# A change to a kernel

A Trainium2 kernel in Tile. Each change is traced through the code before it is run; then its result is given, and at the end why.

## The inputs

The reference program's inputs, by name, type and shape:

~~~text
x: float32 [32, 64, 256]
cond_1024: float32 [32, 256]
L0_cond_W: float32 [256, 512]
L0_cond_b: float32 [256]
L0_cond_alpha: float32 [256]
L0_ffn_W_A: float32 [8, 64, 256]
L0_ffn_W_B: float32 [8, 512, 64]
L0_ffn_W_up: float32 [8, 512, 256]
L0_ffn_W_down: float32 [8, 256, 512]
L1_cond_Wx: float32 [256, 256]
L1_cond_Wh: float32 [256, 256]
L1_cond_b: float32 [256]
L1_ffn_w1: float32 [1024, 256]
L1_ffn_w2: float32 [256, 1024]
~~~

## The kernel

This version passes the check below.

~~~python
from contextlib import ExitStack
from itertools import chain
import concourse.bass as bass
import concourse.tile as tile
from concourse import mybir
from concourse._compat import with_exitstack
from concourse.masks import make_identity
F32 = mybir.dt.float32
BF = mybir.dt.bfloat16
I32 = mybir.dt.int32
U32 = mybir.dt.uint32
AF = mybir.ActivationFunctionType
ALU = mybir.AluOpType
AX = mybir.AxisListType
PSUM = bass.MemoryType.PSUM
DRAM = bass.MemoryType.DRAM
SP = mybir.EngineType.SP
PE, DVE = mybir.EngineType.PE, mybir.EngineType.DVE
ACT, POOL = mybir.EngineType.Activation, mybir.EngineType.Pool
P = 128
B, T, D = 32, 64, 256
KC = D // P
TB = 256
NB = B * T // TB
NS = TB // B
TT = TB // P
E, R, F = 8, 64, 512
FC = F // P
NTT = NB * TT
JT = B * T // P + 1
REG = (JT + 1) * P
NT = (2 * B * T - E) // P + E
DONE = [max(0, 2 * TB // P * (k + 1) - E + 1) for k in range(NB - 1)] + [NT]
FIRST2 = DONE[NB - 2] + 12
ROWS = E * REG
RW = D + 2
YROWS = 2 * B * T
USUAL = 36
G = 4
GW = P // G
WBC = F // 2
WAC = KC * P
STEP = 1.6
WARM = 0.22
SPARSE = 3
AHEAD = 3
WB = AHEAD + 2
XB = AHEAD + 4
HID = 1024
HC = HID // P
EPS = 1e-5
MAGIC = 1.5 * 2.0**23
@with_exitstack
def two_layer_kernel(
    ctx: ExitStack,
    tc: tile.TileContext,
    x_tok: bass.AP,
    x_t: bass.AP,
    cond_t: bass.AP,
    w_c: bass.AP,
    b_c: bass.AP,
    alpha: bass.AP,
    w_a: bass.AP,
    w_b: bass.AP,
    w_up: bass.AP,
    w_dn: bass.AP,
    w_x: bass.AP,
    w_h: bass.AP,
    b_h: bass.AP,
    w1: bass.AP,
    w2: bass.AP,
    out: bass.AP,
):
    nc = tc.nc
    const = ctx.enter_context(tc.tile_pool(name="const", bufs=1))
    keep = ctx.enter_context(tc.tile_pool(name="keep", bufs=1))
    blk = ctx.enter_context(tc.tile_pool(name="blk", bufs=3))
    work = ctx.enter_context(tc.tile_pool(name="work", bufs=3))
    small = ctx.enter_context(tc.tile_pool(name="small", bufs=4))
    wts_p = ctx.enter_context(tc.tile_pool(name="wts_p", bufs=WB))
    dram = ctx.enter_context(tc.tile_pool(name="dram", bufs=1, space=DRAM))
    ps_s = ctx.enter_context(tc.tile_pool(name="ps_s", bufs=2, space=PSUM))
    ps_g = ctx.enter_context(tc.tile_pool(name="ps_g", bufs=1, space=PSUM))
    ps_u = ctx.enter_context(tc.tile_pool(name="ps_u", bufs=1, space=PSUM))
    ps_m = ctx.enter_context(tc.tile_pool(name="ps_m", bufs=3, space=PSUM))
    def load(ap, tag, eng=None):
        t = const.tile(list(ap.shape), F32, tag=tag, name=tag)
        (eng or nc.sync).dma_start(out=t, in_=ap)
        return t
    def load_bias(ap, tag):
        t = const.tile([3 * 32, D], F32, tag=tag, name=tag)
        nc.vector.memset(t, 0.0)
        for i in range(3):
            nc.scalar.dma_start(out=t[32 * i : 32 * i + 1, :], in_=ap)
        return t
    xT = {}
    def load_xT(k):
        xT[k] = blk.tile([P, KC, TB], F32, tag="xT", name=f"xT{k}")
        nc.sync.dma_start(out=xT[k], in_=x_t[:, k])
    warm_in = const.tile([P, 512], BF, tag="warm_in", name="warm_in")
    nc.vector.memset(warm_in, 0.0)
    one_row = const.tile([1, B], F32, tag="one_row", name="one_row")
    nc.vector.memset(one_row, 1.0)
    bc1 = load(b_c, "bc1", nc.scalar)
    bc3 = load_bias(b_c, "bc")
    condT = load(cond_t, "condT", nc.scalar)
    al = load(alpha, "al", nc.scalar)
    bh_f = load_bias(b_h, "bh")
    wc = const.tile([P, 2 * KC, D], F32, tag="wc", name="wc")
    nc.sync.dma_start(out=wc[:, KC : 2 * KC], in_=w_c[:, KC : 2 * KC])
    load_xT(0)
    nc.sync.dma_start(out=wc[:, 0:KC], in_=w_c[:, 0:KC])
    def split3(t, tag):
        out3 = const.tile([3 * 32, D], BF, tag=f"{tag}3", name=f"{tag}3")
        part = small.tile([3 * 32, D], BF, tag="part3", name="part3", bufs=1)
        for i in range(3):
            rows = slice(32 * i, 32 * (i + 1))
            nc.vector.tensor_copy(part, t)
            nc.vector.tensor_copy(out3[rows, :], part[rows, :])
            if i < 2:
                nc.vector.tensor_tensor(t, t, part, ALU.subtract)
        return out3
    ones3 = const.tile([3 * 32, TB], BF, tag="ones3", name="ones3")
    nc.vector.memset(ones3, 1.0)
    bc3 = split3(bc3, "bc")
    leak1 = const.tile([P, KC], F32, tag="leak1", name="leak1")
    nc.vector.tensor_scalar(leak1, al, -1.0, 1.0, ALU.mult, ALU.add)
    leak = const.tile([P, KC, B], F32, tag="leak", name="leak")
    nc.vector.tensor_copy(leak, leak1.unsqueeze(2).to_broadcast([P, KC, B]))
    load_xT(1)
    wa = load(w_a, "wa")
    wx, wh, w1f, w2f, bh3 = [None] * 5
    ident = const.tile([P, P], F32, tag="ident", name="ident")
    make_identity(nc, ident)
    ident_b = const.tile([P, P], BF, tag="identb", name="ident_b")
    nc.vector.tensor_copy(ident_b, ident)
    ones = const.tile([P, TB], F32, tag="ones", name="ones")
    nc.gpsimd.memset(ones, 1.0)
    ones_b = const.tile([P, P], BF, tag="onesb", name="ones_b")
    nc.gpsimd.memset(ones_b, 1.0)
    before_f = const.tile([P, P], F32, tag="before_f", name="before_f")
    nc.gpsimd.affine_select(
        out=before_f, in_=ones[:, 0:P], pattern=[[1, P]], compare_op=ALU.is_gt,
        fill=0.0, base=0, channel_multiplier=-1,
    )
    before = const.tile([P, P], BF, tag="before", name="before")
    nc.vector.tensor_copy(before, before_f)
    half = const.tile([P, TT, 2], F32, tag="half", name="half")
    nc.gpsimd.memset(half, 0.5)
    eid = const.tile([P, E], F32, tag="eid", name="eid")
    ebase = const.tile([P, E], F32, tag="ebase", name="ebase")
    jno = const.tile([P, JT, E], F32, tag="jno", name="jno")
    pno = const.tile([P, 1], F32, tag="pno", name="pno")
    ungiven = keep.tile([P, JT, E], F32, tag="ungiven", name="ungiven")
    htok = keep.tile([P, NTT, 2, RW], F32, tag="htok", name="htok")
    zrow = keep.tile([P, RW], F32, tag="zrow", name="zrow")
    def more_constants():
        nc.gpsimd.iota(eid, [[1, E]], channel_multiplier=0, allow_small_or_imprecise_dtypes=True)
        nc.gpsimd.iota(ebase, [[REG, E]], channel_multiplier=0, allow_small_or_imprecise_dtypes=True)
        nc.gpsimd.iota(
            jno, [[1, JT], [0, E]], channel_multiplier=0, allow_small_or_imprecise_dtypes=True
        )
        nc.gpsimd.iota(
            pno, [[0, 1]], channel_multiplier=1, allow_small_or_imprecise_dtypes=True
        )
        nc.gpsimd.memset(ungiven, 1.0)
        nc.gpsimd.iota(
            htok[:, :, :, D].bitcast(I32), [[P, NTT], [B * T, 2]], channel_multiplier=1
        )
        nc.gpsimd.memset(zrow, 0.0)
        nc.gpsimd.iota(
            zrow[:, D : D + 1].bitcast(I32), [[0, 1]], base=YROWS, channel_multiplier=0
        )
    magic = const.tile([P, 1], F32, tag="magic", name="magic")
    nc.gpsimd.memset(magic, MAGIC)
    xg_rows = dram.tile([ROWS, RW], F32, tag="xg_rows", name="xg_rows")
    yd_rows = dram.tile([YROWS, D], F32, tag="yd_rows", name="yd_rows")
    w_ab = dram.tile([E, P, WBC + WAC], F32, tag="w_ab", name="w_ab")
    spare = []
    def rest():
        nonlocal wx, wh, w1f, w2f, bh3
        more_constants()
        spare.append(nc.sync.dma_start(out=xg_rows[JT * P : (JT + 1) * P, :], in_=zrow))
        for par in range(2):
            for h in range(2):
                nc.sync.dma_start(
                    out=w_ab[par::2, h * R : (h + 1) * R, 0:WBC].rearrange("q r f -> r q f"),
                    in_=w_b[par * R : (par + 1) * R, :, h * WBC : (h + 1) * WBC],
                )
        for kc in range(KC):
            for h in range(2):
                c0 = WBC + kc * P + h * R
                nc.sync.dma_start(
                    out=w_ab[:, :, c0 : c0 + R].rearrange("e p r -> p e r"),
                    in_=wa[:, kc, :].rearrange("p (e r) -> p e r", e=E),
                )
        wx = load(w_x, "wx")
        wh = load(w_h, "wh")
        bh3 = split3(bh_f, "bh")
        w1f = load(w1, "w1f")
        w2f = load(w2.rearrange("p (k a) d -> p k (a d)", k=KC), "w2f")
    hs, hs2 = {}, {}
    def prefill(pst, w, w0, bias3, src):
        for c in range(KC):
            cols = slice(c * P, (c + 1) * P)
            nc.tensor.matmul(
                pst[:, c, :], bias3[:, cols], ones3,
                start=(c == 0), stop=False, skip_group_check=True,
            )
            for kc in range(KC):
                nc.tensor.matmul(
                    pst[:, c, :], w[:, w0 + kc, cols], src[:, kc, :],
                    start=False, stop=(kc == KC - 1), skip_group_check=True,
                )
                yield 0.55
    def recur(pst, w, hp, t):
        s = slice(t * B, (t + 1) * B)
        for c in range(KC):
            for kc in range(KC):
                for j in range(G):
                    f = c * P + j * GW
                    last = nc.tensor.matmul(
                        pst[j * GW : (j + 1) * GW, c, s], w[:, kc, f : f + GW], hp[:, kc, :],
                        start=False, stop=(kc == KC - 1), skip_group_check=True,
                    )
        return last.ins
    def warm(us):
        if us > 0.1:
            idle = ps_m.tile([P, 512], F32, tag="m", name="idle")
            for _ in range(max(1, round(us / WARM))):
                nc.tensor.matmul(idle, warm_in[:, 0:P], warm_in, start=True, stop=True)
    ps1, gate = {}, []
    def pre1(k):
        ps1[k] = ps_s.tile([P, KC, TB], F32, tag="s1", name=f"s1_{k}")
        yield from prefill(ps1[k], wc, KC, bc3, xT[k])
    def pre1_first():
        ps1[0] = ps_s.tile([P, KC, TB], F32, tag="s1", name="s1_0")
        for a, b in ((0, 1), (1, 3), (3, NS)):
            s = slice(a * B, b * B)
            for c in range(KC):
                cols = slice(c * P, (c + 1) * P)
                nc.tensor.matmul(
                    ps1[0][:, c, s],
                    bc3[:, cols] if a else bc1[:, cols], ones3[:, s] if a else one_row,
                    start=(c == 0 and a == 0), stop=False, skip_group_check=True,
                )
                for kc in range(KC):
                    nc.tensor.matmul(
                        ps1[0][:, c, s], wc[:, KC + kc, cols], xT[0][:, kc, s],
                        start=False, stop=(kc == KC - 1), skip_group_check=True,
                    )
            yield 1.5
    def step1(k, t):
        if t == 0:
            hs[k] = blk.tile([P, KC, TB], F32, tag="hs", name=f"hs{k}")
        s = slice(t * B, (t + 1) * B)
        if t:
            hp = hs[k][:, :, (t - 1) * B : t * B]
        else:
            hp = hs[k - 1][:, :, TB - B : TB] if k else condT
        v = small.tile([P, KC, B], F32, tag="v", name="v")
        nc.vector.tensor_tensor(v, hp, leak, ALU.mult)
        last = recur(ps1[k], wc, hp, t)
        g = small.tile([P, KC, B], F32, tag="g", name="g")
        gate[:] = [nc.scalar.activation(g, ps1[k][:, :, s], AF.Sigmoid)]
        gz = small.tile([P, KC, B], F32, tag="gz", name="gz")
        nc.vector.tensor_tensor(gz, g, xT[k][:, :, s], ALU.mult)
        pre = small.tile([P, KC, B], F32, tag="pre", name="pre")
        nc.vector.tensor_tensor(pre, gz, v, ALU.add)
        nc.scalar.activation(hs[k][:, :, s], pre, AF.Tanh)
        return last
    def after(ins, others, why):
        for other in others:
            tc.add_manual_dep(
                ins.ins, other.ins.name,
                mybir.DependencyInfo(mybir.DependencyClass.Sync, mybir.DependencyReason.DATA),
                reason=why,
            )
    taken = keep.tile([P, E], BF, tag="taken", name="taken")
    nc.gpsimd.memset(taken, 0.0)
    scatters, fetches, zeros = [], [], []
    sc = {}
    def score(k, tt):
        if tt == 0:
            sc[k] = small.tile([P, TT, E], F32, tag="sc", name="sc")
        cols = slice(tt * P, (tt + 1) * P)
        pg = ps_m.tile([P, E * R], F32, tag="m", name="pg")
        for kc in range(KC):
            nc.tensor.matmul(
                pg, hs[k][:, kc, cols], wa[:, kc, :],
                start=(kc == 0), stop=(kc == KC - 1),
            )
            if kc == 0:
                yield 0.9
        sq = work.tile([P, E, R], F32, tag="sq", name="sq", bufs=2)
        nc.scalar.activation(sq, pg.rearrange("p (e r) -> p e r", e=E), AF.Square)
        nc.vector.tensor_reduce(sc[k][:, tt, :], sq, AX.X, ALU.add)
        yield 0.9
    def turn_rows(k, tt):
        pt = ps_m.tile([P, D], F32, tag="m", name="pth")
        cols = slice(tt * P, (tt + 1) * P)
        for c in range(KC):
            nc.tensor.transpose(pt[:, c * P : (c + 1) * P], hs[k][:, c, cols], ident)
        nc.scalar.activation(
            htok[:, k * TT + tt, :, 0:D], pt.unsqueeze(1).to_broadcast([P, 2, D]), AF.Copy
        )
    def place(k):
        top = small.tile([P, TT, E], F32, tag="top", name="top")
        best = small.tile([P, TT, E], U32, tag="best", name="best")
        for tt in range(TT):
            nc.vector.max(top[:, tt, :], sc[k][:, tt, :])
            nc.vector.max_index(best[:, tt, :], top[:, tt, :], sc[k][:, tt, :])
        root = small.tile([P, TT, 2], F32, tag="root", name="root")
        nc.gpsimd.tensor_tensor(root, top[:, :, 0:2], half, ALU.pow)
        dif = small.tile([P, TT, 2], F32, tag="dif", name="dif")
        for i in range(2):
            nc.gpsimd.tensor_tensor(dif[:, :, i], root[:, :, i], root[:, :, 1 - i], ALU.subtract)
        bestf = small.tile([P, TT * 2], F32, tag="bestf", name="bestf")
        nc.vector.tensor_copy(bestf.rearrange("p (t i) -> p t i", t=TT), best[:, :, 0:2])
        sel = small.tile([P, TT * 2, E], F32, tag="sel", name="sel")
        nc.vector.tensor_tensor(
            sel, eid.unsqueeze(1).to_broadcast([P, TT * 2, E]),
            bestf.unsqueeze(2).to_broadcast([P, TT * 2, E]), ALU.is_equal,
        )
        both = small.tile([P, TT, E], BF, tag="both", name="both")
        sel4 = sel.rearrange("p (t i) e -> p t i e", t=TT)
        nc.vector.tensor_tensor(both, sel4[:, :, 0, :], sel4[:, :, 1, :], ALU.add)
        for tt in range(TT):
            turn_rows(k, tt)
        yield 0.9
        pr = ps_m.tile([P, TT, E], F32, tag="m", name="prk")
        for tt in range(TT):
            nc.tensor.matmul(pr[:, tt, :], ones_b, taken, start=True, stop=False)
            for u in range(tt):
                nc.tensor.matmul(pr[:, tt, :], ones_b, both[:, u, :], start=False, stop=False)
            nc.tensor.matmul(pr[:, tt, :], before, both[:, tt, :], start=False, stop=True)
        for tt in range(TT):
            nc.vector.tensor_tensor(taken, taken, both[:, tt, :], ALU.add)
        row = small.tile([P, TT, E], F32, tag="row", name="row")
        nc.vector.tensor_tensor(row, pr, ebase.unsqueeze(1).to_broadcast([P, TT, E]), ALU.add)
        mine = small.tile([P, TT * 2, E], F32, tag="mine", name="mine")
        mine4 = mine.rearrange("p (t i) e -> p t i e", t=TT)
        for i in range(2):
            nc.vector.tensor_tensor(mine4[:, :, i, :], sel4[:, :, i, :], row, ALU.mult)
        slot = small.tile([P, TT * 2], I32, tag="slot", name="slot")
        slot_f = small.tile([P, TT * 2], F32, tag="slot_f", name="slot_f")
        nc.vector.tensor_reduce(slot_f, mine, AX.X, ALU.add)
        nc.vector.tensor_copy(slot, slot_f)
        nc.scalar.activation(htok[:, k * TT : (k + 1) * TT, :, D + 1], dif, AF.Sigmoid)
        yield 0.8
        for tt in range(TT):
            for i in range(2):
                j = tt * 2 + i
                scatter(k, htok[:, k * TT + tt, i, :], slot[:, j : j + 1])
                yield 0.0
    def scatter(k, rows, slot):
        s = nc.gpsimd.indirect_dma_start(
            out=xg_rows[:, :],
            out_offset=bass.IndirectOffsetOnAxis(ap=slot, axis=0),
            in_=rows, in_offset=None, bounds_check=E * REG - 1, oob_is_err=True,
        )
        for _, other in scatters + [(k, z) for z in spare]:
            tc.declare_no_dep(s.ins, other.ins, reason="rows of their own")
        for k0, other in fetches:
            if k0 < k:
                tc.declare_no_dep(s.ins, other.ins, reason="tiles that were full before")
        after(s, gate, "a step's products are done")
        scatters.append((k, s))
    tables, first, ready, needed = {}, [], [0], []
    behind = []
    def make_table(k):
        m = DONE[k] - ready[0]
        if not m:
            return
        pc = ps_m.tile([P, E], F32, tag="m", name="pc")
        nc.tensor.matmul(pc, ones_b, taken, start=True, stop=True)
        last = k == NB - 1
        if last:
            write_zeros(pc)
        te = small.tile([P, E], F32, tag="te", name="te")
        up = 0.5 - 0.5 / P
        nc.vector.tensor_scalar(te, pc, 1.0 / P, up if last else -up, ALU.mult, ALU.add)
        nc.vector.tensor_scalar(te, te, MAGIC, -MAGIC, ALU.add, ALU.add)
        av = small.tile([P, JT, E], F32, tag="av", name="av", bufs=2)
        nc.vector.tensor_tensor(av, jno, te.unsqueeze(1).to_broadcast([P, JT, E]), ALU.is_lt)
        nc.vector.tensor_tensor(av, av, ungiven, ALU.mult)
        nth = small.tile([P, JT * E], F32, tag="nth", name="nth", bufs=2)
        avf = av.rearrange("p j e -> p (j e)")
        nc.vector.tensor_tensor_scan(nth, ones[:, 0 : JT * E], avf, 0.0, ALU.mult, ALU.add)
        past = small.tile([P, JT * E], F32, tag="past", name="past", bufs=2)
        nc.vector.tensor_scalar(past, nth, pno, None, ALU.is_le)
        at = small.tile([P, 1], F32, tag="at", name="at")
        nc.vector.tensor_reduce(at, past, AX.X, ALU.add)
        j = small.tile([P, 1], F32, tag="j", name="j")
        nc.vector.tensor_scalar(j, at, 1.0 / E, -0.5 + 0.5 / E, ALU.mult, ALU.add)
        nc.vector.tensor_scalar(j, j, MAGIC, -MAGIC, ALU.add, ALU.add)
        tab = small.tile([P, 2], F32, tag="tab", name="tab")
        nc.vector.scalar_tensor_tensor(tab[:, 0:1], j, -float(E), at, ALU.mult, ALU.add)
        nc.vector.tensor_scalar(j, j, float(P), None, ALU.mult)
        nc.vector.scalar_tensor_tensor(
            tab[:, 1:2], tab[:, 0:1], float(REG), j, ALU.mult, ALU.add
        )
        if last:
            total = small.tile([1, 1], F32, tag="total", name="total", bufs=1)
            nc.vector.tensor_reduce(total, te[0:1, :], AX.X, ALU.add)
            needed.append(keep.tile([1, 1], I32, tag="needed", name="needed"))
            nc.vector.tensor_copy(needed[0], total)
        tables[k] = keep.tile([P, 2], I32, tag=f"table{k}", name=f"table{k}")
        nc.vector.tensor_copy(tables[k], tab)
        if not last:
            nc.vector.scalar_tensor_tensor(avf, nth, float(m), avf, ALU.is_le, ALU.mult)
            nc.vector.tensor_tensor(ungiven, ungiven, av, ALU.subtract)
        first.extend((k, j) for j in range(m))
        ready[0] = DONE[k]
    def write_zeros(counts):
        zslot = small.tile([1, E], I32, tag="zslot", name="zslot", bufs=1)
        nc.vector.tensor_tensor(zslot, counts[0:1, :], ebase[0:1, :], ALU.add)
        for e in range(E):
            r_e = nc.values_load(
                zslot[0:1, e : e + 1], [SP], min_val=e * REG, max_val=e * REG + B * T,
                skip_runtime_bounds_check_because="a count of at most all tokens",
            )
            z = nc.sync.dma_start(out=xg_rows[bass.ds(r_e, P), :], in_=zrow)
            for other in [x for _, x in scatters + fetches] + behind + spare:
                tc.declare_no_dep(z.ins, other.ins, reason="rows nobody had so far")
            behind.append(z)
    wab, wue, wde, xg, xgT, ghT, aT, ys = {}, {}, {}, {}, {}, {}, {}, {}
    def t_load(i):
        k, j = first[i]
        e_i = nc.values_load(
            tables[k][j : j + 1, 0:1], [SP], min_val=0, max_val=E - 1,
            skip_runtime_bounds_check_because="a remainder of a division by E",
        )
        r_i = nc.values_load(
            tables[k][j : j + 1, 1:2], [SP], min_val=0, max_val=ROWS - P,
            skip_runtime_bounds_check_because="tiles start in a region or in the spare one",
        )
        xg[i] = wts_p.tile([P, RW], F32, tag="xg", name=f"xg{i}", bufs=XB)
        f = nc.sync.dma_start(out=xg[i], in_=xg_rows[bass.ds(r_i, P), :])
        for k0, other in scatters:
            if k0 > k:
                tc.declare_no_dep(f.ins, other.ins, reason="a tile that was full before")
        if k < NB - 1:
            for other in behind + spare:
                tc.declare_no_dep(f.ins, other.ins, reason="a tile that was full before")
        after(f, [other for k0, other in scatters if k0 <= k], "its rows")
        if k == NB - 1:
            after(f, behind + spare, "rows of zeros")
        fetches.append((k, f))
        wab[i] = wts_p.tile([P, WBC + WAC], F32, tag="wab", name=f"wab{i}")
        nc.sync.dma_start(out=wab[i], in_=w_ab[bass.ds(e_i, 1)].rearrange("o p c -> (o p) c"))
        wue[i] = wts_p.tile([P, KC, F], F32, tag="wue", name=f"wue{i}")
        nc.sync.dma_start(out=wue[i], in_=w_up[:, bass.ds(e_i, 1)].rearrange("p o k f -> p (o k) f"))
        wde[i] = wts_p.tile([P, FC, D], F32, tag="wde", name=f"wde{i}")
        nc.sync.dma_start(out=wde[i], in_=w_dn[:, bass.ds(e_i, 1)].rearrange("p o c d -> p (o c) d"))
    def t_turn(i):
        pt = ps_m.tile([P, KC, P], F32, tag="m", name="ptx")
        for c in range(KC):
            nc.tensor.transpose(pt[:, c, :], xg[i][:, c * P : (c + 1) * P], ident)
        xgT[i] = work.tile([P, KC, P], F32, tag="xgT", name=f"xgT{i}")
        nc.vector.tensor_copy(xgT[i], pt)
    def t_gh(i):
        pt = ps_m.tile([P, P], F32, tag="m", name="pgh")
        for kc in range(KC):
            nc.tensor.matmul(
                pt, wab[i][:, WBC + kc * P : WBC + (kc + 1) * P], xgT[i][:, kc, :],
                start=(kc == 0), stop=(kc == KC - 1),
            )
        ghT[i] = work.tile([P, P], F32, tag="ghT", name=f"ghT{i}")
        nc.vector.tensor_copy(ghT[i], pt)
    sls, stores, early = {}, [], []
    def t_g(i):
        g = ps_g.tile([P, 2, F], F32, tag="g", name="g")
        for j in range(FC // 2):
            for h in range(2):
                rows = slice(h * R, (h + 1) * R)
                nc.tensor.matmul(
                    g[:, h, j * P : (j + 1) * P],
                    wab[i][rows, j * P : (j + 1) * P], ghT[i][rows, :],
                    start=True, stop=True,
                )
        gv = g[:, :, 0 : 2 * P]
        sg = work.tile([P, 2, 2 * P], F32, tag="sg", name="sg", bufs=2)
        nc.scalar.activation(sg, gv, AF.Sigmoid)
        sls[i] = work.tile([P, 2, 2 * P], F32, tag="sl", name="sl", bufs=2)
        nc.vector.tensor_tensor(sls[i], sg, gv, ALU.mult)
    def t_up(i):
        u = ps_u.tile([P, FC, P], F32, tag="u", name="u")
        for f in range(FC):
            for kc in range(KC):
                nc.tensor.matmul(
                    u[:, f, :], wue[i][:, kc, f * P : (f + 1) * P], xgT[i][:, kc, :],
                    start=(kc == 0), stop=(kc == KC - 1),
                )
            if f == 1:
                yield
        aT[i] = work.tile([P, FC, P], F32, tag="a", name=f"a{i}", bufs=2)
        nc.vector.tensor_tensor(
            aT[i], sls[i].rearrange("p h (j c) -> p (h j) c", c=P), u, ALU.mult
        )
    def t_down(i):
        y = ps_m.tile([P, D], F32, tag="m", name="y")
        for f in range(FC):
            nc.tensor.matmul(
                y, aT[i][:, f, :], wde[i][:, f, :],
                start=(f == 0), stop=(f == FC - 1),
            )
            if f == 1:
                yield
        ys[i] = work.tile([P, D], F32, tag="ys", name=f"ys{i}")
        nc.scalar.activation(ys[i], y, AF.Identity, scale=xg[i][:, D + 1 : D + 2])
        s = nc.gpsimd.indirect_dma_start(
            out=yd_rows[:, :],
            out_offset=bass.IndirectOffsetOnAxis(ap=xg[i][:, D : D + 1].bitcast(I32), axis=0),
            in_=ys[i][:, :], in_offset=None, bounds_check=YROWS - 1, oob_is_err=False,
        )
        for other in stores:
            tc.declare_no_dep(s.ins, other.ins, reason="rows of their own")
        if i >= FIRST2:
            for other in early:
                tc.declare_no_dep(s.ins, other.ins, reason="not of scan 2's first block")
        stores.append(s)
    def tiles(lo, hi):
        loaded = lo
        for j in range(lo - 2, hi + 1):
            while ready[0] < min(j + 3, hi):
                yield None
            while loaded < min(j + 1 + AHEAD, ready[0], hi):
                t_load(loaded)
                loaded += 1
            if lo <= j < hi:
                t_g(j)
                yield 0.7
                for _ in t_up(j):
                    yield 0.9
                yield 0.9
            if lo <= j + 1 < hi:
                t_gh(j + 1)
            if lo <= j + 2 < hi:
                t_turn(j + 2)
            yield 0.9
            if lo <= j - 1:
                for _ in t_down(j - 1):
                    yield 0.9
                yield 0.9
    acc, yk = {}, {}
    def fetch(k):
        acc[k] = wts_p.tile([P, TT, D], F32, tag="wab", name=f"acc{k}")
        nc.sync.dma_start(out=acc[k], in_=x_tok[:, k])
        yk[k] = wts_p.tile([P, 2, TT, D], F32, tag="wde", name=f"yk{k}")
        for i in range(2):
            r0 = i * B * T + k * TB
            f = nc.sync.dma_start(
                out=yk[k][:, i], in_=yd_rows[r0 : r0 + TB, :].rearrange("(t p) d -> p t d", p=P)
            )
            after(f, stores, "the products")
            if k == 0:
                early.append(f)
    def combine(k):
        for i in range(2):
            nc.vector.tensor_tensor(acc[k], acc[k], yk[k][:, i], ALU.add)
    ps2 = {}
    xn, pre2 = {}, {}
    def x_turn(k):
        xn[k] = work.tile([P, KC, TB], F32, tag="xn", name="xn", bufs=2)
        pt = ps_m.tile([P, KC, TB], F32, tag="m", name="pt")
        for c in range(KC):
            for tt in range(TT):
                nc.tensor.transpose(
                    pt[:, c, tt * P : (tt + 1) * P], acc[k][:, tt, c * P : (c + 1) * P], ident
                )
        nc.scalar.activation(xn[k], pt, AF.Copy)
    def x_mm(k, i):
        if i == 0:
            ps2[k] = ps_s.tile([P, KC, TB], F32, tag="s1", name=f"s2_{k}")
            pre2[k] = prefill(ps2[k], wx, 0, bh3, xn[k])
        next(pre2[k], None)
    def step2(k, t):
        if t == 0:
            hs2[k] = blk.tile([P, KC, TB], F32, tag="hs", name=f"hs2_{k}")
        s = slice(t * B, (t + 1) * B)
        if t:
            hp = hs2[k][:, :, (t - 1) * B : t * B]
        else:
            hp = hs2[k - 1][:, :, TB - B : TB] if k else condT
        recur(ps2[k], wh, hp, t)
        nc.scalar.activation(hs2[k][:, :, s], ps2[k][:, :, s], AF.Tanh)
    wq, ws_ = {}, {}
    def quant_w(name, src):
        n1, n2 = src.shape[1], src.shape[2]
        part = small.tile([P, 1], F32, tag="part", name="part")
        nc.vector.tensor_reduce(part, src, AX.XY, ALU.add, apply_absolute_value=True)
        pm = ps_m.tile([P, 1], F32, tag="m", name="pm")
        nc.tensor.matmul(pm, ones[:, 0:P], part, start=True, stop=True)
        s = const.tile([P, 1], F32, tag=f"s_{name}", name=f"s_{name}")
        nc.vector.tensor_scalar(s, pm, 1.0 / (P * n1 * n2), EPS, ALU.mult, ALU.max)
        inv = small.tile([P, 1], F32, tag="inv", name="inv")
        nc.vector.reciprocal(inv, s)
        q = const.tile([P, n1, n2], BF, tag=f"q_{name}", name=f"q_{name}")
        wq[name] = q if name == "w1" else q.rearrange("p k (a d) -> p (k a) d", d=D)
        ws_[name] = s
        yield
        nc.vector.tensor_scalar(src, src, inv, 1.0, ALU.mult, ALU.min)
        yield
        nc.vector.tensor_scalar(src, src, -1.0, MAGIC, ALU.max, ALU.add)
        yield
        nc.vector.tensor_scalar(q, src, -MAGIC, None, ALU.add)
        yield
    def scales(am, s_w, tag):
        n = am.shape[1]
        nc.vector.tensor_scalar(am, am, EPS, None, ALU.max)
        sc = small.tile([P, n], F32, tag=f"qs{tag}", name="qs")
        nc.vector.reciprocal(sc, am)
        nc.vector.tensor_scalar(sc, sc, 127.0, None, ALU.mult)
        dq = small.tile([P, n], F32, tag=f"dq{tag}", name="dq")
        nc.vector.tensor_scalar(dq, am, 1.0 / 127.0, s_w, ALU.mult, ALU.mult)
        return sc, dq
    def integers(r, src, sc, tag):
        n = src.shape[-1]
        nc.scalar.activation(r, src, AF.Identity, bias=magic, scale=sc)
        q = work.tile([P, n], BF, tag=f"q{tag}", name="q", bufs=2)
        nc.vector.tensor_scalar(q, r, -MAGIC, 127.0, ALU.add, ALU.min)
        return q
    h1, dq1, q1, q1T, q2, dq2, am2, q2T = {}, {}, {}, {}, {}, {}, {}, {}
    def a_in(k):
        ph = ps_m.tile([P, TT, D], F32, tag="m", name="ph")
        for tt in range(TT):
            for c in range(KC):
                nc.tensor.transpose(
                    ph[:, tt, c * P : (c + 1) * P], hs2[k][:, c, tt * P : (tt + 1) * P], ident
                )
        am = small.tile([P, TT], F32, tag="ama", name="am")
        nc.vector.tensor_reduce(am, ph, AX.X, ALU.max, apply_absolute_value=True)
        sc, dq1[k] = scales(am, ws_["w1"], "a")
        r = work.tile([P, TT, D], F32, tag="ra", name="r", bufs=1)
        q1[k] = [integers(r[:, tt], ph[:, tt], sc[:, tt : tt + 1], "a") for tt in range(TT)]
    def a_turn(k):
        pt = ps_m.tile([P, TT, KC, P], BF, tag="m", name="ptb")
        for tt in range(TT):
            for c in range(KC):
                nc.tensor.transpose(pt[:, tt, c, :], q1[k][tt][:, c * P : (c + 1) * P], ident_b)
        q1T[k] = work.tile([P, TT, KC, P], BF, tag="qTa", name="qT", bufs=2)
        nc.vector.tensor_scalar(q1T[k], pt, -128.0, None, ALU.max)
    def a_mm(k, tt, o):
        if o == 0:
            h1[k, tt] = wts_p.tile([P, HID], F32, tag="wue", name="h1")
            pm1[0] = ps_g.tile([P, HID // 512, 512], F32, tag="g", name="pm1")
        cols = slice(o * 512, (o + 1) * 512)
        for kc in range(KC):
            nc.tensor.matmul(
                pm1[0][:, o, :], q1T[k][:, tt, kc, :], wq["w1"][:, kc, cols],
                start=(kc == 0), stop=(kc == KC - 1),
            )
        nc.scalar.activation(
            h1[k, tt][:, cols], pm1[0][:, o, :], AF.Gelu, scale=dq1[k][:, tt : tt + 1]
        )
    pm1 = [None]
    def b_max(k, tt):
        am2[k, tt] = small.tile([P, 1], F32, tag="amb", name="am")
        nc.vector.tensor_reduce(
            am2[k, tt], h1[k, tt], AX.X, ALU.max, apply_absolute_value=True
        )
    def b_int(k, tt):
        sc, dq2[k, tt] = scales(am2[k, tt], ws_["w2"], "b")
        q2[k, tt] = integers(h1[k, tt], h1[k, tt], sc, "b")
    def b_turn(k, tt):
        pt = ps_m.tile([P, HC, P], BF, tag="m", name="ptb")
        for c in range(HC):
            nc.tensor.transpose(pt[:, c, :], q2[k, tt][:, c * P : (c + 1) * P], ident_b)
        q2T[k, tt] = work.tile([P, HC, P], BF, tag="qTb", name="qT", bufs=2)
        nc.vector.tensor_scalar(q2T[k, tt], pt, -128.0, None, ALU.max)
    def b_mm(k, tt):
        po = ps_u.tile([P, D], F32, tag="u", name="po")
        for c in range(HC):
            nc.tensor.matmul(
                po, q2T[k, tt][:, c, :], wq["w2"][:, c, :],
                start=(c == 0), stop=(c == HC - 1),
            )
        o = work.tile([P, D], F32, tag="o", name="o")
        nc.vector.scalar_tensor_tensor(o, po, dq2[k, tt], acc[k][:, tt, :], ALU.mult, ALU.add)
        r0 = k * TB + tt * P
        nc.sync.dma_start(out=out[r0 : r0 + P, :], in_=o)
    def run(*gens):
        for g in gens:
            for _ in g:
                pass
    def pull(g, cost):
        while cost > 0:
            c = next(g, None)
            if c is None:
                break
            cost -= c
        return cost
    tile_s = tiles(0, USUAL)
    first_pre = pre1_first()
    warm(3.4)
    next(first_pre)
    firsts = {}
    for k in range(SPARSE):
        load_xT(k + 2)
        firsts[k] = score(k, 0)
        late = score(k - 1, 1) if k else iter(())
        placing = place(k - 1) if k else iter(())
        ahead = pre1(k + 1)
        work_of = [[late], [late], [placing], [placing, ahead], [ahead, placing],
                   [firsts[k], placing], [firsts[k], placing], [ahead, ahead, placing]]
        if k == 0:
            work_of = [[first_pre], [first_pre], [ahead], [ahead], [ahead],
                       [firsts[0]], [firsts[0]], [ahead]]
        for t in range(NS):
            last = step1(k, t)
            with tc.issue_after(last):
                left = 1.1 - sum(next(g, 0.0) for g in work_of[t])
                warm(left)
            if k == 0 and t == 1:
                rest()
        run(firsts[k], late, placing, ahead)
        if k:
            make_table(k - 1)
    for k in range(SPARSE, NB + 1):
        if k + 2 < NB:
            load_xT(k + 2)
        late, placing = score(k - 1, 1), place(k - 1)
        ahead = pre1(k + 1) if k + 1 < NB else iter(())
        if k < NB:
            firsts[k] = score(k, 0)
        else:
            gate.clear()
        for t in range(NS):
            left = STEP
            if k < NB:
                step1(k, t)
            left -= next(late if t < 2 else placing, 0.0)
            if k < NB and 4 <= t < 6:
                left -= next(firsts[k])
            if t % 2:
                left -= 0.5 - pull(ahead, 0.5)
            pull(tile_s, left)
        run(placing, *([firsts[k]] if k < NB else []))
        make_table(k - 1)
    def slowly(*gens):
        for g in gens:
            for _ in g:
                for _ in range(8):
                    yield
    quants = slowly(quant_w("w1", w1f), quant_w("w2", w2f))
    early_2 = wanted = None
    for _ in tile_s:
        next(quants, None)
        if len(stores) == FIRST2 and not early:
            fetch(0)
        if len(stores) == FIRST2 + 1 and wanted is None:
            wanted = nc.values_load(
                needed[0], [PE, DVE, ACT, POOL, SP], min_val=0, max_val=NT,
                skip_runtime_bounds_check_because="the tables' tiles",
            )
        if len(stores) == FIRST2 + 2 and early_2 is None:
            combine(0)
            x_turn(0)
            early_2 = [(x_mm, 0, i) for i in range(2 * KC)]
        elif early_2:
            what, *rest = early_2.pop(0)
            what(*rest)
    for what, *rest in early_2:
        what(*rest)
    run(quants)
    with tc.If(wanted > USUAL):
        run(tiles(USUAL, NT))
    BESIDE = [
        [(b_int, -2, 1), (a_in, -1)],
        [(b_turn, -2, 0), (x_turn, 1)],
        [(a_turn, -1), (b_mm, -2, 0)],
        [(a_mm, -1, 0, 0), (b_turn, -2, 1), (x_mm, 1, 0)],
        [(a_mm, -1, 0, 1), (x_mm, 1, 1)],
        [(a_mm, -1, 1, 0), (b_mm, -2, 1), (b_max, -1, 0)],
        [(a_mm, -1, 1, 1), (x_mm, 1, 2), (b_int, -1, 0)],
        [(x_mm, 1, 3), (b_max, -1, 1), (combine, 2)],
    ]
    fetch(1)
    for k in range(NB + 2):
        if k + 2 < NB:
            fetch(k + 2)
        for t in range(NS):
            if k < NB:
                step2(k, t)
            for what, off, *rest in BESIDE[t] if k else ([(combine, 2)] if t == 7 else []):
                if 0 <= k + off < NB:
                    what(k + off, *rest)
        if k == 0:
            combine(1)
            x_turn(1)
            for i in range(2 * KC):
                x_mm(1, i)
def _layouts(i):
    def split(a, n):
        return a.reshape(n, P, *a.shape[1:]).swapaxes(0, 1)
    xs = i["x"].transpose(1, 0, 2).reshape(B * T, D)
    return {
        "x_tok": xs.reshape(NB, TT, P, D).transpose(2, 0, 1, 3),
        "x_t": xs.reshape(NB, TB, KC, P).transpose(3, 0, 2, 1),
        "cond_t": split(i["cond_1024"].T, KC),
        "w_c": split(i["L0_cond_W"].T, 2 * KC),
        "b_c": i["L0_cond_b"].reshape(1, D),
        "alpha": i["L0_cond_alpha"].reshape(KC, P).T,
        "w_a": split(i["L0_ffn_W_A"].reshape(E * R, D).T, KC),
        "w_b": i["L0_ffn_W_B"].reshape(E // 2, 2, F, R).transpose(1, 3, 0, 2).reshape(P, E // 2, F),
        "w_up": i["L0_ffn_W_up"].reshape(E, F, KC, P).transpose(3, 0, 2, 1),
        "w_dn": i["L0_ffn_W_down"].reshape(E, D, FC, P).transpose(3, 0, 2, 1),
        "w_x": split(i["L1_cond_Wx"], KC),
        "w_h": split(i["L1_cond_Wh"], KC),
        "b_h": i["L1_cond_b"].reshape(1, D),
        "w1": split(i["L1_ffn_w1"].T, KC),
        "w2": split(i["L1_ffn_w2"].T, HC),
    }
def kernel(**inputs):
    import numpy as _np
    import concourse.bacc as _bacc
    import concourse.tile as _tile
    from concourse.bass_utils import run_bass_kernel_spmd as _run
    nc = _bacc.Bacc("TRN2", target_bir_lowering=False, num_devices=1)
    arrays, args = {}, []
    for name, a in _layouts({k: _np.asarray(v) for k, v in inputs.items()}).items():
        a = _np.ascontiguousarray(a)
        arrays[f"in_{name}_dram"] = a
        args.append(nc.dram_tensor(f"in_{name}_dram", a.shape, F32, kind="ExternalInput").ap())
    args.append(nc.dram_tensor("out_dram", (B * T, D), F32, kind="ExternalOutput").ap())
    with _tile.TileContext(nc) as tc:
        two_layer_kernel(tc, *args)
    r = _run(nc, [arrays], core_ids=[0])
    got = r.results[0]["out_dram"]
    return _np.ascontiguousarray(got.reshape(T, B, D).transpose(1, 0, 2))
~~~

## The check

Each version is built for the chip and then run in the instruction-level simulator with its race detector on. The run must end, and the outputs must be finite and agree with the reference within bounds. A version can fail by a data race, a semaphore race, a deadlock, NaN or inf, wrong values, a read of memory that it has not written, or a refusal by the build. The simulator fills memory that was never written with NaN and refuses most reads of bytes that still belong to an earlier tile. Tile gives a tile its slot at its first write; tiles of one tag take their slots in the order in which the code first writes them, while other ready work may be reordered; a deadlock over slots is found when the kernel is built. The race detector takes semaphore waits and drains, with what follows from them, as order. Queue order serves between TensorE's matmuls and transposes, except in the row-tile case below; on another engine it does not order a compute instruction's write after an earlier compute instruction's read, whatever the distance. It also counts as data races, when nothing orders them, two engines on one PSUM bank and 32-partition quadrant, reads included; two matmuls from different row tiles of one tiling mode into one bank and quadrant; and two Pool instructions in which different Q7 cores both read or both write the same 16 partitions, the cores being counted from each operand's start partition. A wait on an engine's compute instruction covers its earlier compute instructions. Most reads of SBUF or PSUM bytes last written under another tensor's name are refused, padding included.

## Change 1, to the kernel above

~~~diff
--- before.py
+++ after.py
@@ -35,7 +35,7 @@
 ROWS = E * REG
 RW = D + 2
 YROWS = 2 * B * T
-USUAL = 36
+USUAL = 35
 G = 4
 GW = P // G
 WBC = F // 2
@@ -520,12 +520,13 @@
             for other in early:
                 tc.declare_no_dep(s.ins, other.ins, reason="not of scan 2's first block")
         stores.append(s)
-    def tiles(lo, hi):
+    def tiles(lo, hi, begun=0):
         loaded = lo
+        some = hi + begun
         for j in range(lo - 2, hi + 1):
-            while ready[0] < min(j + 3, hi):
+            while ready[0] < min(j + 3, some):
                 yield None
-            while loaded < min(j + 1 + AHEAD, ready[0], hi):
+            while loaded < min(j + 1 + AHEAD, ready[0], some):
                 t_load(loaded)
                 loaded += 1
             if lo <= j < hi:
@@ -534,9 +535,9 @@
                 for _ in t_up(j):
                     yield 0.9
                 yield 0.9
-            if lo <= j + 1 < hi:
+            if lo <= j + 1 < some:
                 t_gh(j + 1)
-            if lo <= j + 2 < hi:
+            if lo <= j + 2 < some:
                 t_turn(j + 2)
             yield 0.9
             if lo <= j - 1:
@@ -691,7 +692,7 @@
                 break
             cost -= c
         return cost
-    tile_s = tiles(0, USUAL)
+    tile_s = tiles(0, USUAL, 1)
     first_pre = pre1_first()
     warm(3.4)
     next(first_pre)
@@ -749,12 +750,12 @@
         next(quants, None)
         if len(stores) == FIRST2 and not early:
             fetch(0)
-        if len(stores) == FIRST2 + 1 and wanted is None:
+        if len(stores) == FIRST2 and wanted is None:
             wanted = nc.values_load(
                 needed[0], [PE, DVE, ACT, POOL, SP], min_val=0, max_val=NT,
                 skip_runtime_bounds_check_because="the tables' tiles",
             )
-        if len(stores) == FIRST2 + 2 and early_2 is None:
+        if len(stores) == FIRST2 + 1 and early_2 is None:
             combine(0)
             x_turn(0)
             early_2 = [(x_mm, 0, i) for i in range(2 * KC)]
@@ -765,7 +766,10 @@
         what(*rest)
     run(quants)
     with tc.If(wanted > USUAL):
-        run(tiles(USUAL, NT))
+        t_g(USUAL)
+        run(t_up(USUAL), t_down(USUAL))
+    with tc.If(wanted > USUAL + 1):
+        run(tiles(USUAL + 1, NT))
     BESIDE = [
         [(b_int, -2, 1), (a_in, -1)],
         [(b_turn, -2, 0), (x_turn, 1)],
~~~

### Trace

1. The hunks in order.
 - `USUAL = 35`: the bound of the unconditional tiles, 36 before.
 - `tiles(lo, hi, begun=0)` with `some = hi + begun`: readiness and loading run to `some` (tags xg, wab, wue, wde).
 - `t_gh` and `t_turn` also run to `some` (tags xgT, ghT and PSUM tag m); `t_g`, `t_up` and `t_down` stay at `hi`.
 - `tile_s = tiles(0, USUAL, 1)`: hi 35, some 36.
 - The `wanted` load moves to 33 stores, and `combine(0)`/`x_turn(0)` to 34 (tags m, xn, then s1 through `x_mm`).
 - The conditional part splits: tile 35's `t_g`, `t_up` and `t_down` under `wanted > 35`, then `tiles(36, NT)` under `wanted > 36`.

2. Constants. NT = (4096-8)//128 + 8 = 31 + 8 = 39. DONE is 0, 1, 5, 9, 13, 17, 21, 39, so FIRST2 = 21 + 12 = 33. JT = 17 and REG = 2304. `first` receives 39 entries in all, so index 35 exists once `make_table(7)` has run.

3. First trips of `tiles(0, 35, 1)`.
 - At j = -2 it waits for `ready[0]` of min(1, 36) = 1, loads up to min(2, ready) and turns tile 0.
 - At j = -1 it does `t_gh(0)` and `t_turn(1)`; at j = 0, `t_g(0)`.
 - A middle trip, j = 10, needs ready 13 and loads to min(14, ready).
 These limits equal the old ones, since old hi was also 36.

4. Last trips.
 - j = 32: `loaded < min(36, 39, 36)` loads tile 35; `t_turn(34)`.
 - j = 33: `t_turn(35)`, because 35 < 36; `t_down(32)` makes the 33rd store.
 - j = 34: `t_g(34)`, `t_up(34)`, `t_gh(35)`, `t_down(33)`: the 34th store.
 - j = 35: no `t_g`, no `t_gh(36)`, no `t_turn(37)`; `t_down(34)`: the 35th store.
 So `xg[35]`, `wab[35]`, `wue[35]`, `wde[35]`, `xgT[35]` and `ghT[35]` all exist and are written before the If. Tile 35 lacks exactly the three calls that the first If makes.

5. Are the trigger counts still met at a yield? `t_down(32)` appends its store before the generator ends and `yield 0.9` follows, so length 33 is seen. There `fetch(0)` runs, and in the same pass `wanted` is loaded. Length 34 is seen after `t_down(33)`, and `early_2` gets four items. Three yields remain at j = 35 (after the turn, inside `t_down` at f == 1, and after it), popping three items; `for what, *rest in early_2` runs the fourth. Had the old counts stayed, 35 stores would be seen only at the last yield; the new ones leave room. `early_2` is never None at its loop.

6. Who writes what `wanted` reads? `needed[0]` is written in `make_table(7)` by `nc.vector.tensor_copy(needed[0], total)`, in the loop before. An earlier load has the same writer behind it. Its range 0 to 39 covers both comparisons.

7. Is tile 35 safe to load and turn when `wanted` is 35 or less? Then every `nth` is at most 35 at p = 35, so `at` = 136, j rounds to 17, the expert is 136 - 136 = 0 and the row is 17·128 = 2176. Those are the spare rows, filled by `xg_rows[JT * P : (JT + 1) * P, :]` from `zrow`; `after(f, behind + spare, "rows of zeros")` orders the read. The data is finite, and skipping its products loses only rows with destination YROWS, which are dropped anyway.

8. Is every wanted tile processed once? wanted = 36: the first If does tile 35, the second is skipped. wanted = 39: the second runs `tiles(36, 39)` with `begun` 0, loading 36, 37 and 38 at j = 34 and 35. wanted = 35: neither runs. No tile is skipped or doubled. `run(t_up(USUAL), t_down(USUAL))` exhausts `t_up` first, so `aT[35]` is made before `t_down`'s body starts; `sls[35]` comes from `t_g`.

9. Could slots deadlock? wab has WB = 5 slots. Tiles 31..35 hold them at j = 32; `acc0` comes after tile 35 in code order, as before, and takes tile 31's slot, whose last reader `t_g(31)` is behind. In the second If 36, 37 and 38 follow into the slots of 32, 33 and 34; `acc1` takes 35's, whose reader `t_g(35)` sits in the first If, earlier in code. For wde, `yk0` takes 31's slot after `t_down(31)`, and 36..38 come after `t_down(32)` to `t_down(34)`. wue's 36..38 come after `t_up(31)` to `t_up(33)`. xg has seven slots. xgT and ghT have three each, and 35 is the last before the Ifs. Nothing waits for a later release.

10. PSUM: ps_s 2, ps_g 2, ps_u 1 and ps_m 3 banks make 8, unchanged. In the If `t_g(35)` takes tag g after tile 34's `sg` and `sls` readers, with the two row halves in separate banks, and `t_up(35)` takes u after `aT[34]`. `x_turn(0)`'s `pt` in tag m is drained by its own copy. The new position of `combine(0)` gives tags no new holder that lasts.

11. DRAM order. Stores 33 and 34, and 35 inside the If, are declared free of `early`; their index is at least FIRST2, and FIRST2, `fetch(0)`'s point and the table order are unchanged. `combine(0)` only waits for the fetch it reads. `fetch(1)` comes after both Ifs and takes `after(f, stores, ...)` over all 39 stores, conditional ones among them.

12. What is new for the Ifs: `wue[35]` and `wde[35]` are loaded outside, but their only readers are inside. When the first If is skipped, PE never waits for those two loads there. Does a later writer of the slot overtake the load? A release depends on all accessors of the tile, the loading DMA included, so the next occupant must be ordered after the load itself. How waits are accounted at the join of a skipped If lies with the builder and is not printed; the dependency that matters is recorded. The same holds for `ghT[35]`, written by DVE outside.

13. Quantisation: fewer yields pull `quants`, but `run(quants)` stands before the Ifs and finishes `wq` and `ws_` before `a_in`.

14. Weighing: no first-met fault was found. The riskiest new access is the read of `wde[35]` and `xg[35]` inside `t_down(35)`; it closes through `t_load(35)` at j = 32, outside the If, and through the release over all accessors. A residue of doubt stays with wait accounting across a skipped If, which would show as a data race. The forecast is a pass.

Verdict before the run: it passes the check (chance of passing: 80 in 100).

### Result

The version passed the check. It also gave the right result on a Trainium2 chip.

## Why change 1 passed

A near version deadlocked:

~~~text
DeadlockException: Deadlock detected!
Tile xgT36_4728 (needed by I-4696, BassTileConditionalBlock from kernel.py::771) is waiting for a slot of tag 'xgT' of pool 'work' (bufs=3); only 1 of that tag's slots is held (by xgT35_4580), but this control-flow block can't start until as many are free as its body uses.
If the tiles on a line above must be live at the same time, raise bufs= for their tag or give some of them another tag.
  line 831, in kernel: with _tile.TileContext(nc) as tc:
~~~

From that version to this one:

~~~diff
--- before.py
+++ after.py
@@ -769,6 +769,6 @@
         t_g(USUAL)
         run(t_up(USUAL), t_down(USUAL))
-        with tc.If(wanted > USUAL + 1):
-            run(tiles(USUAL + 1, NT))
+    with tc.If(wanted > USUAL + 1):
+        run(tiles(USUAL + 1, NT))
     BESIDE = [
         [(b_int, -2, 1), (a_in, -1)],
~~~

The place that could break is the room for the conditional tiles' slots. `tiles(USUAL + 1, NT)` covers tiles 36, 37 and 38, and `t_turn` makes an `xgT` for each: all three slots of a tag of pool `work` with bufs=3. The message gives the rule: a control-flow block "can't start until as many are free as its body uses". It names `xgT35` as the one slot held.

`t_turn(35)` fills that tile before either If, and its last reader is `t_up(USUAL)` inside `with tc.If(wanted > USUAL)`. In the near version the inner If stood inside that same block. Likely `xgT35` is released only after the outer block, since Tile schedules an If as one unit; the message does not print where the release lies. The inner block then waits for a slot that only the end of its own enclosing block frees.

Here `with tc.If(wanted > USUAL + 1):` stands beside the first If. The first block makes no `xgT`; it only reads one. Once it ends, `xgT35` can go, and the second block can have all three slots. The nesting is all that differs between the two versions.

The data is right as well: when `wanted` is over 35, tile 35 gets its missing `t_g`, `t_up` and `t_down` once, and tiles 36 to 38 run only when it is over 36.

The trace in hindsight. The forecast was right. Step 9 decided the slots but asked only about later releases in code order. It counted "xgT and ghT have three each" without asking that a block have all its slots free at its start, so the separation of the two Ifs went unexamined.

Step 7 is false in "nth is at most 35 at p = 35". Tile 35 is entry 35 - 21 = 14 of the last table, so p = 14, and at most 35 - 21 = 14 ungiven tiles remain. `at` = 136 and row 2176 still follow.

Step 12 left wait accounting across a skipped If to the builder. The pass settles the race doubt for the path that the check ran; whether that run skipped either If is not printed.

To carry over. When a tile made before an If is last read inside it, and more tiles of its tag are made conditionally, check that each block whose body uses only tiles of that tag that it makes itself can have as many slots free at its start as its body uses. A nested If may be unable to start while its enclosing block keeps such a tile alive.
